# A change to a kernel

A Trainium2 kernel in raw Bass. Each change is traced through the code before it is run; then its result is given, and at the end why.

## The inputs

From the reference program:

~~~python
kernel_name = 'mk_vit_tower_postln_d1_tok_img256_r4_00bbb9'
~~~

The reference program's inputs, by name, type and shape:

~~~text
x: float32 [64, 64, 64, 1]
L0_tok_p_w: float32 [32, 3]
L0_tok_p_b: float32 [32]
L0_tok_fw: float32 [4, 2, 32, 32, 12, 12, 2]
L0_tok_w1_w: float32 [4, 32, 32]
L0_tok_w1_b: float32 [4, 32]
L0_tok_w2_w: float32 [4, 32, 32]
L0_tok_w2_b: float32 [4, 32]
L0_tok_q1_w: float32 [4, 32]
L0_tok_q1_b: float32 [4]
L0_tok_q2_w: float32 [1, 4]
L0_tok_q2_b: float32 [1]
L0_attn_Wq_comp: float32 [64, 64]
L0_attn_Wkv_comp: float32 [64, 64]
L0_attn_Wqc: float32 [64, 48]
L0_attn_Wqr: float32 [64, 16]
L0_attn_Wkc: float32 [64, 48]
L0_attn_Wkr: float32 [64, 16]
L0_attn_Wv: float32 [64, 64]
L0_ffn_router_w1: float32 [64, 32]
L0_ffn_router_b1: float32 [32]
L0_ffn_router_w2: float32 [32, 6]
L0_ffn_router_b2: float32 [6]
L0_ffn_expert_w1: float32 [6, 64, 64]
L0_ffn_expert_b1: float32 [6, 64]
L0_ffn_expert_w2: float32 [6, 64, 64]
L0_ffn_expert_b2: float32 [6, 64]
L0_ffn_expert_w3: float32 [6, 64, 64]
L0_ffn_expert_b3: float32 [6, 64]
~~~

## The kernel

This version passes the check below. Parts that the changes do not touch are left out, as marked.

~~~python
from contextlib import ExitStack
import numpy as np
import concourse.bass as bass
from concourse import mybir
F32 = mybir.dt.float32
F32R = mybir.dt.float32r
ALU = mybir.AluOpType
ACT = mybir.ActivationFunctionType
AX = mybir.AxisListType
B, S, C, L, NQ = 64, 64, 32, 4, 4
NKX, NKY = 24, 12
BP = B // 2
OG = C // 4
K6 = NKY // 2
PM = K6 * 2 * NKX
D, E, HID, RH = 64, 6, 64, 32
HR = 16
NEG = -3.0e38
LAYOUT = [("ident", 128), ("row_inv", 128), ("col_inv", 128), ("col_fwd", 64), ("row_fwd", 224),
          ("gx_part", 4), ("gy_row", 32), ("same", 16), ("rep", 128), ("pick_out", 128),
          ("gmodes", PM), ("quarter", 4), ("of_pair", BP),
          ("cos_q", 64), ("sin_q", 64), ("cos_k", 64), ("sin_k", 64), ("causal", 64), ("rank", 6), ("own", 16)]
AT = {}
for _name, _width in LAYOUT:
    AT[_name] = (sum(w for n, w in LAYOUT[:len(AT)]), _width)
NCONST = sum(w for _, w in LAYOUT)
def constants():
# ... lines 28 to 73 left out
    fields = np.stack([np.tile(grid[:, None], (1, S)), np.tile(grid[None], (S, 1)), np.ones((S, S))])
# ... lines 75 to 95 left out
    for n, m in (("cos", cos), ("sin", sin)):
        f[n + "_k"][:] = np.tile(m, (2, 1))
        f[n + "_q"][:] = np.tile(m, (2, 1)) / np.sqrt(D)
# ... lines 99 to 102 left out
SMALL = [("px", 32), ("q1T", 4), ("w2n", L * 32), ("comps", 8), ("q1b", 1), ("q2", 1), ("q2b", 1),
         ("b1", L), ("w2b", L), ("WqcT", 64), ("WkvcT", 64), ("Wq", 64), ("Wqs", 64),
         ("Wk", 64), ("Wks", 64), ("Wv", 64), ("rw1", 32), ("rw2", 6), ("rb1", 1), ("rb2", 6),
         ("eb1", 3), ("eb2", 3), ("eb3", D)]
SAT = {}
for _name, _width in SMALL:
    SAT[_name] = (sum(w for n, w in SMALL[:len(SAT)]), _width)
NSMALL = sum(w for _, w in SMALL)
def program(nc, x, fw, w12, pT, small, ew, const, out):
    with ExitStack() as ctx:
        def sb(name, *shape, dtype=F32):
            return ctx.enter_context(nc.sbuf_tensor(name, [128, *shape], dtype))
        def sem(name):
            return ctx.enter_context(nc.semaphore(name))
        ps = ctx.enter_context(nc.psum_tensor("ps", [128, 8, 512], F32))
        cs = sb("cs", NCONST)
        sm = sb("sm", NSMALL)
        def K(name):
            a, w = AT[name]
            return cs[:, a:a + w]
        def W(name):
            a, w = SAT[name]
            return sm[:, a:a + w]
        H = sb("H", BP, K6, 2, NKX)
        Z = sb("Z", K6, NKX, BP, 2)
        G = sb("G", BP, 2, 4, 32)
# ... lines 129 to 137 left out
        V = sb("V", 2, OG, 128, dtype=F32R)
        ci = sb("ci", 2, 128, dtype=F32R)
        R = sb("R", 2, 32, 2, OG, 2)
        RT = sb("RT", 2, 2, 4, 2, 64)
        US = sb("US", OG, 128)
        U = [sb(name, 2 * NKY, C, dtype=F32R) for name in ("u_first", "u_rest")]
        rf = sb("rf", 2, 224, dtype=F32R)
        XS = sb("XS", NKY, 2, C)
        XT = sb("XT", PM)
# ... lines 147 to 150 left out
        XN = R[:].rearrange("p a b c d e -> p (a b c d e)")
        UX = XN[:, 0:2 * NKY * BP].rearrange("p (m b) -> p m b", b=BP)
        XNT = RT[:].rearrange("p a b c d e -> p (a b c d e)")
        HC = Z1[:].rearrange("p a b c d -> p (a b c d)")[:, 0:PM]
        pb = Z1[:].rearrange("p a b c d -> p (a b c d)")[:, PM:PM + 128]
        PSEL = Z[:].rearrange("p a b c d -> p (a b c d)")[:, 0:BP * 128]
        load_s = sem("load_s")
        load_fw = sem("load_fw")
        load_w12 = sem("load_w12")
        load_p = sem("load_p")
        load_x = sem("load_x")
        load_xg = sem("load_xg")
        wr_zero = sem("wr_zero")
        w_neg = sem("w_neg")
        w1_neg = sem("w1_neg")
        setup_pe = sem("setup_pe")
        setup_dve = sem("setup_dve")
        q_cur = sem("q_cur")
        e_pe = sem("e_pe")
        e_act = sem("e_act"); e_dve = sem("e_dve")
        hc_ps = sem("hc_ps"); psel_ready = sem("psel_ready"); h0_ps = sem("h0_ps"); h0_sb = sem("h0_sb")
        g_init = sem("g_init")
        mix_pe = sem("mix_pe")
        z_act = sem("z_act"); z_dve = sem("z_dve")
        dc_ready = sem("dc_ready")
        h_whole = sem("h_whole")
        pe_w1 = sem("pe_w1"); pe_t = sem("pe_t"); pe_a = sem("pe_a"); pe_b = sem("pe_b")
        pe_c = sem("pe_c"); pe_tu = sem("pe_tu"); pe_d = sem("pe_d")
        pe_t2 = sem("pe_t2"); pe_w2 = sem("pe_w2"); pe_g = sem("pe_g")
        z1_re = sem("z1_re"); z1_im = sem("z1_im"); zt_0 = sem("zt_0"); zt_1 = sem("zt_1")
        v_first = sem("v_first"); v_rest = sem("v_rest")
        ci_first = sem("ci_first"); ci_rest = sem("ci_rest")
        r_ready = sem("r_ready"); us_ready = sem("us_ready"); rt_ready = sem("rt_ready"); u_first = sem("u_first"); u_rest = sem("u_rest")
        x_re = sem("x_re"); x_im = sem("x_im"); xt_ready = sem("xt_ready"); h_add = sem("h_add"); g_add = sem("g_add")
        stored = sem("stored")
        waited = sem("waited")
        tail_load = sem("tail_load")
        def r_part(h, q):
            return R[:].rearrange("p i g h o x -> p h o (i g) x")[:, h, 4 * q:4 * q + 4]
        def zt_copy(copy, half):
            src = ps[0:96, 4 + half, 0:384].rearrange("p (a g o) -> p g a o", g=2 * OG, o=2)
            return copy(Zt[0:96].rearrange("p g h a o -> p (g h) a o")[:, :, 12 * half:12 * half + 12, :], src)
        def u_parts(q, h):
            src = ps[:, 6 + q, :].rearrange("p (g h m) -> p g h m", g=4, h=2)[:, :, h, 0:48].rearrange("p g (o m) -> p g o m", o=2)
            return src, [u[:].rearrange("p m (g h o) -> p g h o m", g=OG, h=2)[:, 4 * q:4 * q + 4, h] for u in U]
        HB = (slice(0, 48), slice(64, 112))
        def xs_copy(copy, ri):
            return copy(XS[0:48, :, ri, :], ps[64 * ri:64 * ri + 48, 6, 0:384].rearrange("p (a c) -> p a c", c=C))
        block = ctx.enter_context(nc.Block())
        xg = x.rearrange("b (h t l z) (u y) o -> u z h l t b (y o)", h=2, t=8, l=2, u=2)
        Zf = Z[:].rearrange("p a b c d -> p (a b c d)")
        Hf = H[:].rearrange("p a b c d -> p (a b c d)")
        Ff = fws[:].rearrange("p a b c -> p (a b c)")
        NT = 16 * 128
        TOK, XTT, QT, KT = [Zf[:, NT * i:NT * i + NT] for i in range(4)]
        VT, PR, PT, Y1 = [Hf[:, NT * i:NT * i + NT] for i in range(4)]
        N1, N1T, T0, T1 = [Ff[:, NT * i:NT * i + NT] for i in range(4)]
        RHS = QT
        H1 = [KT[:, 512 * i:512 * i + 512] for i in range(3)]
        H2 = [VT[:, 512 * i:512 * i + 512] for i in range(3)]
        GP = PR[:, 0:1536]
        OUT = T0
# ... lines 213 to 229 left out
        T = {n: sem("t_" + n) for n in names}
        @block.sync
        def _(sp):
# ... lines 233 to 238 left out
            def layer_w12(l):
                for kyp in range(2):
                    for ri in range(2):
                        r = 64 * kyp + 32 * ri
                        sp.dma_start(w1c[r:r + 32, r:r + 32], w12[bass.ds(l, 1), 0, :, :].rearrange("a i o -> (a i) o")).then_inc(load_w12, 16)
                        sp.dma_start(w2c[r:r + 32, r:r + 32], w12[bass.ds(l, 1), 1, :, :].rearrange("a i o -> (a i) o")).then_inc(load_w12, 16)
            sp.dma_start(fws[:].rearrange("p a b c -> p (a b c)"), fw[0]).then_inc(load_fw, 16)
            layer_w12(0)
            with sp.Fori(0, L - 1) as l:
                sp.wait_ge(mix_pe, (l + 1) * 18)
                sp.dma_start(fws[:].rearrange("p a b c -> p (a b c)"), fw[bass.ds(l + 1, 1)].rearrange("a p n -> (a p) n")).then_inc(load_fw, 16)
                sp.wait_ge(pe_w2, (l + 1) * BP)
                layer_w12(l + 1)
            sp.wait_ge(mix_pe, L * 18)
            XG = fws[:].rearrange("p a b c -> p (a b c)")[:, 0:BP * 256].rearrange("p (b h l y) -> p h l b y", h=2, l=2, y=32)
# ... lines 254 to 261 left out
            for e in range(E):
                r, q = slice(64 * (e % 2), 64 * (e % 2) + 64), 128 * (e // 2) + 64 * (e % 2)
                sp.dma_start(ew2[r, q:q + 64], ew[r, 384 + 64 * (e // 2):448 + 64 * (e // 2)]).then_inc(T["t_load"], 16)
                sp.dma_start(ew3[r, q:q + 64], ew[r, 576 + 64 * (e // 2):640 + 64 * (e // 2)]).then_inc(T["t_load"], 16)
            sp.wait_ge(pe_g, L * BP)
            sp.dma_start(ew1, ew[:, 0:384]).then_inc(T["t_load"], 16)
            od = out.rearrange("(h p i) x d -> p i x h d", p=2, i=2)
# ... lines 269 to 276 left out
        def _(pe):
            mm = pe.matmul
            def own_wait():
                pe.sem_inc(waited, 1)
            pe.wait_ge(load_s, 32)
            for l in range(L):
# ... lines 283 to 327 left out
            def front(n, t):
                src = Z[:, :, :, bass.ds(t, 1), :]
                mm(ps[:, 4, 0:PM], w1c[:, :], src.rearrange("p k x a b -> p k (a b) x"), start=True, stop=True).then_inc(pe_w1, 1)
            def front_t(n):
                pe.wait_ge(z1_im, 4 * n + 4)
                for k in range(K6):
                    a = pe.transpose(ps[0:96, 4 + k // 3, 128 * (k % 3):128 * (k % 3) + 128],
                                     Z1[:, k].rearrange("p a b c -> p (a b c)"), K("ident"))
                a.then_inc(pe_t, 1)
            def front_a(n):
                pe.wait_ge(zt_0, n + 1)
                pe.wait_ge(zt_1, n + 1)
                for og in range(OG):
                    a = mm(ps[0:112, 4 + og // 4, 128 * (og % 4):128 * (og % 4) + 128],
                           Zt[0:96, og].rearrange("p h a b -> p (h a b)")[:, 0:112], K("row_inv")[0:96, :], start=True, stop=True)
                    if og % 4 == 3:
                        a.then_inc(pe_a, 1)
            def back1(n, q):
                for h in range(2):
                    pe.wait_ge(v_rest, 4 * n + 2 * q + h + 1)
                    if q == 1 and h == 1:
                        pe.wait_ge(g_add, n + 1)
                    for part in range(2):
                        a = mm(ps[:, 2 * q + h, :], ci[0:112, part, :],
                               V[0:112, h, 4 * q:4 * q + 4, :].rearrange("p a b -> p (a b)"), start=(part == 0), stop=(part == 1))
                    a.then_inc(pe_b, 1)
            def back2(n):
                pe.wait_ge(h_add, n + 1)
                for q in range(2):
                    pe.wait_ge(r_ready, 4 * n + 2 * q + 2)
                    own_wait()
                    for h in range(2):
                        a = mm(ps[64 * h:64 * h + 64, 6 + q, :], K("col_fwd"),
                               r_part(h, q), start=True, stop=True)
                    a.then_inc(pe_c, 1)
            def back3(n):
                for q in range(2):
                    pe.wait_ge(us_ready, 2 * n + q + 1)
                    for og in range(4):
                        a = pe.transpose(ps[:, 6 + q, 128 * og:128 * og + 112], US[0:112, 4 * q + og, :], K("ident")[0:112, 0:112])
                    a.then_inc(pe_tu, 1)
            def back4(n):
                pe.wait_ge(u_rest, 4 * n + 4)
                for j in range(2):
                    for f, u in ((0, 0), (1, 0), (0, 1)):
                        a = mm(ps[0:112, 6, 0:384], rf[:, f, 112 * j:112 * j + 112],
                               U[u][:, NKY * j:NKY * j + NKY, :].rearrange("p a b -> p (a b)"), start=(j == f == u == 0), stop=(j == 1 and u == 1))
                a.then_inc(pe_d, 1)
            def grow(n):
                pe.wait_ge(rt_ready, 2 * n + 2)
                for v in range(2):
                    for xt in range(4):
                        a = mm(ps[32 * xt:32 * xt + 32, 3, 0:256], qs[:, v].rearrange("p a b -> p (a b)"),
                               RT[:, :, :, xt, v, :], start=(v == 0), stop=(v == 1))
                a.then_inc(pe_g, 1)
            def back5(n):
                pe.wait_ge(x_re, n + 1)
                pe.wait_ge(x_im, n + 1)
                own_wait()
                xs = XS[0:48].rearrange("p (k a) b c -> p k (a b c)", a=2)
                for k in range(K6):
                    a = pe.transpose(ps[:, 7, 48 * k:48 * k + 48], xs[:, k], K("ident")[0:48, 0:48])
                a.then_inc(pe_t2, 1)
            def back6(n):
                pe.wait_ge(xt_ready, n + 1)
                mm(ps[:, 6, 0:PM], w2c[:, :], XT[:, :], start=True, stop=True).then_inc(pe_w2, 1)
            with pe.Fori(0, L) as l:
                pe.wait_ge(h_whole, l + 1)
                pe.wait_ge(load_fw, l * 16 + 16)
                pe.wait_ge(w_neg, l * 2 + 2)
                for m in range(18):
                    if m >= 4:
                        pe.wait_ge((z_act, z_dve)[m % 2], l * 9 + (m - 4) // 2 + 1)
                    own_wait()
                    for s in range(8):
                        k, kxi = divmod(8 * m + s, NKX)
                        for kyp in range(2):
                            r = slice(64 * kyp, 64 * kyp + 64)
                            a = mm(ps[r, m % 4, 64 * s:64 * s + 64], fws[r, 8 * m + s].rearrange("p a b -> p (a b)"),
                                   H[r, :, k, :, kxi], start=True, stop=True)
                    a.then_inc(mix_pe, 1)
                pe.wait_ge(z_act, l * 9 + 9)
                pe.wait_ge(z_dve, l * 9 + 9)
                pe.wait_ge(q_cur, l + 1)
                pe.wait_ge(ci_rest, 1)
                pe.wait_ge(load_w12, l * 128 + 128)
                pe.wait_ge(w1_neg, l * 2 + 2)
                front(l * BP, 0)
                front_t(l * BP)
                front_a(l * BP)
                back1(l * BP, 0)
                with pe.Fori(0, BP - 1) as t:
                    n = l * BP + t
                    back1(n, 1)
                    front(n + 1, t + 1)
                    back2(n)
                    front_t(n + 1)
                    back3(n)
                    front_a(n + 1)
                    back4(n)
                    grow(n)
                    back5(n)
                    back1(n + 1, 0)
                    back6(n)
                n = l * BP + (BP - 1)
                back1(n, 1)
                back2(n)
                back3(n)
                back4(n)
                grow(n)
                back5(n)
                back6(n)
            pe.wait_ge(h_whole, L + 1)
            pe.wait_ge(T["prep"], 5)
            g6 = G[:].rearrange("p (h r) i (a b) y -> p h r i a b y", r=2, a=2)
            for j in range(4):
                if j < 3:
                    pe.wait_ge(T["relu_p"], j + 1)
                else:
                    pe.wait_ge(T["relu_a"], 1)
                for bpp in range(2):
                    for xh in range(2):
                        r = 64 * bpp + 32 * xh
                        o = ps[r:r + 32, 4 + j, :].rearrange("p (h i z y) -> p h i z y", h=4, i=2, z=2)
                        for yh in range(2):
                            for xl in range(2):
                                a = mm(o[:, :, :, yh, :], fo[:, yh, xl, :], g6[:, 4 * j:4 * j + 4, bpp, :, xh, xl, :],
                                       start=(xl == 0), stop=(xl == 1))
                a.then_inc(T["h_ps"], 1)
            def turn(j, bank0, src, ready, done):
                pe.wait_ge(ready, j + 1)
                for k in range(4):
                    c = 512 * j + 128 * k
                    a = pe.transpose(ps[:, bank0 + j, 128 * k:128 * k + 128], src[:, c:c + 128], K("ident"))
                a.then_inc(done, 1)
            for j in range(4):
                turn(j, 0, TOK, T["h_sb"], T["xt_ps"])
            pe.wait_ge(T["xt_sb"], 4)
# ... lines 466 to 486 left out
            def values(j):
                pe.wait_ge(T["pt_sb"], j + 1)
                for k in range(4):
                    for i in range(2):
                        c = 512 * j + 128 * k + 64 * i
                        for p in range(2):
                            r = slice(64 * p, 64 * p + 64)
                            a = mm(ps[r, 4 + j, 128 * k + 64 * i:128 * k + 64 * i + 64], PT[r, c:c + 64], VT[r, c:c + 64], start=True, stop=True)
                a.then_inc(T["o_ps"], 1)
# ... lines 496 to 546 left out
        def _(act):
# ... lines 548 to 560 left out
            act.wait_ge(setup_dve, 2)
            cp(G[:].rearrange("p b i x y -> p (b i) (x y)"), S0[:].rearrange("p x y -> p (x y)").unsqueeze(1).to_broadcast([128, 2 * BP, 128])).then_inc(g_init, 1)
            act.wait_ge(load_fw, 16)
            for kyp in range(2):
                r = slice(64 * kyp + 32, 64 * kyp + 64)
                act.mul(fws[r, :, 0, :], fws[r, :, 0, :], -1.0).then_inc(w_neg, 1)
            def back_a(n):
                for q in range(2):
                    for h in range(2):
                        act.wait_ge(pe_b, 4 * n + 2 * q + h + 1)
                        act.activation(r_part(h, q), ps[:, 2 * q + h, :].rearrange("p (g a x) -> p g a x", g=4, x=2), ACT.Relu).then_inc(r_ready, 1)
            def back_b(n):
                for q in range(2):
                    act.wait_ge(pe_c, 2 * n + q + 1)
                    cp(US[:, 4 * q:4 * q + 4, :].rearrange("p a b -> p (a b)"), ps[:, 6 + q, :]).then_inc(us_ready, 1)
            def front_z(n):
                act.wait_ge(pe_t, n + 1)
                zt_copy(act.copy, 0).then_inc(zt_0, 1)
            def back_u(n):
                for q in range(2):
                    act.wait_ge(pe_tu, 2 * n + q + 1)
                    for h in range(2):
                        src, (first, rest) = u_parts(q, h)
                        cp(first, src).then_inc(u_first, 1)
            def front_v(n):
                for q in range(2):
                    act.wait_ge(pe_a, 2 * n + q + 1)
                    for h in range(2):
                        cp(V[HB[h], h, 4 * q:4 * q + 4, :].rearrange("p a b -> p (a b)"), ps[HB[h], 4 + q, :]).then_inc(v_first, 1)
            def back_c(n):
                act.wait_ge(pe_d, n + 1)
                xs_copy(act.copy, 1).then_inc(x_im, 1)
                act.wait_ge(pe_t2, n + 1)
                cp(XT[:, :], ps[:, 7, 0:PM]).then_inc(xt_ready, 1)
            with act.Fori(0, L) as l:
                for m in range(0, 18, 2):
                    act.wait_ge(mix_pe, l * 18 + m + 1)
                    cp(Z[:].rearrange("p a b c d -> p (a b c d)")[:, 512 * m:512 * m + 512], ps[:, m % 4, :]).then_inc(z_act, 1)
                front_z(l * BP)
                front_v(l * BP)
                with act.Fori(0, BP - 1) as t:
                    n = l * BP + t
                    back_a(n)
                    back_b(n)
                    front_z(n + 1)
                    back_u(n)
                    front_v(n + 1)
                    back_c(n)
                n = l * BP + (BP - 1)
                back_a(n)
                back_b(n)
                back_u(n)
                back_c(n)
            act.wait_ge(h_whole, L + 1)
            gf = G[:].rearrange("p a b c d -> p (a b c d)")
            act.wait_ge(T["relu_d"], 1)
            act.activation(gf[:, 6144:8192], gf[:, 6144:8192], ACT.Relu).then_inc(T["relu_a"], 1)
            for j in range(4):
                act.wait_ge(T["h_ps"], j + 1)
                act.activation(TOK[:, 512 * j:512 * j + 512], ps[:, 4 + j, :], ACT.Identity, bias=W("q2b")).then_inc(T["h_sb"], 1)
            for j in range(4):
                act.wait_ge(T["xt_ps"], j + 1)
                cp(XTT[:, 512 * j:512 * j + 512], ps[:, j, :]).then_inc(T["xt_sb"], 1)
            for j in range(4):
                act.wait_ge(T["v_ps"], j + 1)
                cp(VT[:, 512 * j:512 * j + 512], ps[:, j, :]).then_inc(T["v_sb"], 1)
            for j in range(4):
                act.wait_ge(T["s_sh"], j + 1)
                c = slice(512 * j, 512 * j + 512)
                act.activation(PR[:, c], T0[:, c], ACT.Exp).then_inc(T["p_exp"], 1)
            for j in range(4):
                act.wait_ge(T["pt_ps"], j + 1)
                cp(PT[:, 512 * j:512 * j + 512], ps[:, j, :]).then_inc(T["pt_sb"], 1)
            def ln_square(j):
                c = slice(512 * j, 512 * j + 512)
                act.wait_ge(T["ln_c"], j + 1)
                act.activation(T1[:, c], T0[:, c], ACT.Square).then_inc(T["ln_sq"], 1)
            def ln_root(j):
                g = slice(8 * j, 8 * j + 8)
                act.wait_ge(T["ln_v"], j + 1)
                act.activation(st[:, 2, g], st[:, 1, g], ACT.Sqrt).then_inc(T["ln_std"], 1)
# ... lines 642 to 652 left out
            def hidden(n):
                for p in range(3):
                    act.wait_ge(T["l1_ps"], 3 * n + p + 1)
                    act.activation(H1[p], ps[:, (3 * n + p) % 2, :], ACT.Relu, bias=W("eb1")[:, p:p + 1]).then_inc(T["l1_sb"], 1)
                for p in range(3):
                    act.wait_ge(T["l2_ps"], 3 * n + p + 1)
                    act.activation(H2[p], ps[:, 2 + (3 * n + p) % 2, :], ACT.Relu, bias=W("eb2")[:, p:p + 1]).then_inc(T["l2_sb"], 1)
# ... lines 660 to 675 left out
        def _(ve):
            chain = [0]
            step = sem("ve_step")
            def then(ins):
                chain[0] += 1
                ins.then_inc(step, 1)
                ve.wait_ge(step, chain[0])
# ... lines 683 to 686 left out
            ve.wait_ge(load_s, 32)
            cp(XT[0:32, 0:128].rearrange("p (a q) -> p a q", q=4), W("q1T")[0:32, :].unsqueeze(1).to_broadcast([32, 32, 4]))
            ve.wait_ge(ci_first, 1)
            tt(ci[:, 1, :], K("col_inv"), ci[:, 0, :], ALU.subtract)
# ... lines 691 to 694 left out
            for l in range(L):
                tt(qs_all[:, l].rearrange("p v m q -> p (v m) q"), ps[:, 1, 4 * l:4 * l + 4].unsqueeze(1).to_broadcast([128, 16, 4]),
                   K("same").unsqueeze(2).to_broadcast([128, 16, 4]), ALU.mult)
            ve.wait_ge(T["w_ps"], 1)
            ve.wait_ge(wr_zero, 1)
# ... lines 700 to 703 left out
            then(ve.reduce_sum(comp[:, 8:9], comp[:, 3:8], AX.X))
            then(tt(comp[:, 9:10], comp[:, 8:9], W("q1b"), ALU.add))
            then(ts(gxp[:, :], K("gx_part"), comp[:, 1:2], comp[:, 9:10], ALU.mult, ALU.add))
            for xr in range(4):
                a = ts(S0[:, xr, :], K("gy_row"), comp[:, 2:3], gxp[:, xr:xr + 1], ALU.mult, ALU.add)
            a.then_inc(setup_dve, 1)
            for j in range(2):
                ve.wait_ge(e_pe, 2 * j + 2)
                cp(XNT[:, 1024 * j + 512:1024 * j + 1024], ps[:, 2 * j + 1, :]).then_inc(e_dve, 1)
            ve.wait_ge(e_pe, 6)
            cp(US[:, 4:8, :].rearrange("p a b -> p (a b)"), ps[:, 5, :]).then_inc(e_dve, 1)
            dst = UX.rearrange("p m (j h k o) -> p j h k o m", j=2, h=2, o=2)
            for j in range(2):
                ve.wait_ge(e_pe, 7 + j)
                src = ps[:, 6 + j, :].rearrange("p (k h m) -> p k h m", k=4, h=2)
                for h in range(2):
                    a = cp(dst[:, j, h], src[:, :, h, 0:48].rearrange("p k (o m) -> p k o m", o=2))
            a.then_inc(e_dve, 1)
            ve.wait_ge(hc_ps, 1)
            cp(HC, ps[:, 4, 0:PM])
            ve.wait_ge(e_pe, 9)
            xs_copy(cp, 0).then_inc(e_dve, 1)
            then(tt(pb.rearrange("p (a c) -> p a c", a=4), K("quarter").unsqueeze(2).to_broadcast([128, 4, 32]),
                    W("px").unsqueeze(1).to_broadcast([128, 4, 32]), ALU.mult))
            for t in range(BP):
                a = ts(PSEL[:, 128 * t:128 * t + 128], pb, K("of_pair")[:, t:t + 1], None, ALU.mult)
            a.then_inc(psel_ready, 1)
            for t in range(BP):
                ve.wait_ge(h0_ps, t + 1)
                tt(H[:, t].rearrange("p a b c -> p (a b c)"), ps[:, t % 4, 0:PM], HC, ALU.add).then_inc(h0_sb, 1)
            ve.wait_ge(g_init, 1)
            ve.wait_ge(h0_sb, BP)
            ve.sem_inc(g_add, 1)
            ve.sem_inc(h_add, 1)
            ve.sem_inc(h_whole, 1)
            def z1(n):
                ve.wait_ge(pe_w1, n + 1)
                tt(Z1[:, :, 0].rearrange("p k i x -> p k (i x)"), ps[:, 4, 0:PM].rearrange("p (k m) -> p k m", k=K6),
                   dc[:].rearrange("p k i x -> p k (i x)"), ALU.add).then_inc(z1_re, 1)
                ve.wait_ge(z1_re, n + 1)
                for kyp in range(2):
                    j0, j1 = slice(64 * kyp, 64 * kyp + 32), slice(64 * kyp + 32, 64 * kyp + 64)
                    cp(Z1[j1, :, 1].rearrange("p k i x -> p k (i x)"), Z1[j0, :, 0].rearrange("p k i x -> p k (i x)")).then_inc(z1_im, 1)
                    ts(Z1[j0, :, 1].rearrange("p k i x -> p k (i x)"), Z1[j1, :, 0].rearrange("p k i x -> p k (i x)"),
                       -1.0, None, ALU.mult).then_inc(z1_im, 1)
            def turn_r(n, i):
                if i == 0:
                    ve.wait_ge(r_ready, 4 * n + 4)
                ve.transpose(RT[:, i].rearrange("p a b c d -> p (a b c d)"), R[:, i].rearrange("p a b c d -> p (a b c d)")).then_inc(rt_ready, 1)
            def front_z(n):
                ve.wait_ge(pe_t, n + 1)
                zt_copy(cp, 1).then_inc(zt_1, 1)
            def front_v(n, q, hs=(0, 1)):
                for h in hs:
                    ve.wait_ge(v_first, 4 * n + 2 * q + h + 1)
                    tt(V[HB[1 - h], h, 4 * q:4 * q + 4, :].rearrange("p a b -> p (a b)"), ps[HB[h], 4 + q, :],
                       V[HB[h], h, 4 * q:4 * q + 4, :].rearrange("p a b -> p (a b)"), ALU.subtract).then_inc(v_rest, 1)
            def back_u(n):
                for q in range(2):
                    ve.wait_ge(u_first, 4 * n + 2 * q + 2)
                    for h in range(2):
                        src, (first, rest) = u_parts(q, h)
                        tt(rest, src, first, ALU.subtract).then_inc(u_rest, 1)
            def back_x(n):
                ve.wait_ge(pe_d, n + 1)
                xs_copy(cp, 0).then_inc(x_re, 1)
            def back_g(n, t):
                ve.wait_ge(pe_g, n + 1)
                gd = G[:, bass.ds(t, 1)].rearrange("p a i x y -> p (a i x y)")
                tt(gd, gd, ps[:, 3, 0:256], ALU.add).then_inc(g_add, 1)
            def back_h(n, t):
                ve.wait_ge(pe_w2, n + 1)
                hd = H[:, bass.ds(t, 1)].rearrange("p a k i x -> p (a k i x)")
                tt(hd, hd, ps[:, 6, 0:PM], ALU.add).then_inc(h_add, 1)
            with ve.Fori(0, L) as l:
                ve.wait_ge(h_whole, l + 1)
                ts(dc[:, 0, :, 0], W("b1")[:, bass.ds(l, 1)].to_broadcast([128, 2]), float(S), None, ALU.mult).then_inc(dc_ready, 1)
                for m in range(1, 18, 2):
                    ve.wait_ge(mix_pe, l * 18 + m + 1)
                    cp(Z[:].rearrange("p a b c d -> p (a b c d)")[:, 512 * m:512 * m + 512], ps[:, m % 4, :]).then_inc(z_dve, 1)
                ve.wait_ge(dc_ready, l + 1)
                z1(l * BP)
                front_z(l * BP)
                front_v(l * BP, 0)
                front_v(l * BP, 1)
                with ve.Fori(0, BP - 1) as t:
                    n = l * BP + t
                    z1(n + 1)
                    turn_r(n, 0)
                    front_z(n + 1)
                    back_u(n)
                    turn_r(n, 1)
                    front_v(n + 1, 0, (0,))
                    back_x(n)
                    front_v(n + 1, 0, (1,))
                    back_g(n, t)
                    front_v(n + 1, 1)
                    back_h(n, t)
                n = l * BP + (BP - 1)
                turn_r(n, 0)
                turn_r(n, 1)
                back_u(n)
                back_x(n)
                back_g(n, BP - 1)
                back_h(n, BP - 1)
                ve.wait_ge(h_add, l * BP + BP + 1)
                hdc = H[0:32, :, 0, :, 0]
                ve.scalar_tensor_tensor(out=hdc, in0=W("w2b")[0:32, bass.ds(l, 1)].unsqueeze(2).to_broadcast([32, BP, 2]), scalar=float(S), in1=hdc,
                                        op0=ALU.mult, op1=ALU.add).then_inc(h_whole, 1)
            ve.wait_ge(h_whole, L + 1)
            gf = G[:].rearrange("p a b c d -> p (a b c d)")
            ve.wait_ge(load_xg, 16 * 64)
            c = slice(6144, 8192)
            ve.scalar_tensor_tensor(out=gf[:, c], in0=Ff[:, c], scalar=comp[:, 0:1], in1=gf[:, c], op0=ALU.mult, op1=ALU.add).then_inc(T["relu_d"], 1)
            b8 = [128, 8, 64]
            for j in range(4):
                c = slice(512 * j, 512 * j + 512)
                for w in range(4):
                    dst = (QT, T0, KT, T1)[w][:, c].rearrange("p (a b) -> p a b", b=64)
                    ve.wait_ge(T["qk_ps"], 4 * j + w + 1)
                    tt(dst, ps[:, 4 * (j % 2) + w, :].rearrange("p (a b) -> p a b", b=64),
                       K(("cos_q", "sin_q", "cos_k", "sin_k")[w]).unsqueeze(1).to_broadcast(b8), ALU.mult).then_inc(T["qk_mul"], 1)
            ve.wait_ge(T["qk_sb"], 8)
            for j in range(4):
                c = slice(512 * j, 512 * j + 512)
                t0 = T0[:, c].rearrange("p (a b) -> p a b", b=64)
                ve.wait_ge(T["s_ps"], j + 1)
                then(tt(t0, ps[:, 4 + j, :].rearrange("p (a b) -> p a b", b=64), K("causal").unsqueeze(1).to_broadcast(b8), ALU.add))
                then(ve.reduce_max(st[:, 0, 8 * j:8 * j + 8], t0, AX.X))
                tt(t0, t0, st[:, 0, 8 * j:8 * j + 8].unsqueeze(2).to_broadcast(b8), ALU.subtract).then_inc(T["s_sh"], 1)
            for j in range(4):
                c = slice(512 * j, 512 * j + 512)
                pj = PR[:, c].rearrange("p (a b) -> p a b", b=64)
                ve.wait_ge(T["p_exp"], j + 1)
                then(ve.reduce_sum(st[:, 1, 8 * j:8 * j + 8], pj, AX.X))
                then(ve.reciprocal(st[:, 2, 8 * j:8 * j + 8], st[:, 1, 8 * j:8 * j + 8]))
                tt(pj, pj, st[:, 2, 8 * j:8 * j + 8].unsqueeze(2).to_broadcast(b8), ALU.mult).then_inc(T["p_sb"], 1)
            def norm_1(j):
                c, g = slice(512 * j, 512 * j + 512), slice(8 * j, 8 * j + 8)
                y3, t3 = [v[:, c].rearrange("p (a b) -> p a b", b=64) for v in (Y1, T0)]
                ve.wait_ge(T["o_ps"], j + 1)
                then(tt(Y1[:, c], ps[:, 4 + j, :], TOK[:, c], ALU.add))
                then(ve.reduce_sum(st[:, 0, g], y3, AX.X))
                then(ts(st[:, 0, g], st[:, 0, g], 1.0 / D, None, ALU.mult))
                tt(t3, y3, st[:, 0, g].unsqueeze(2).to_broadcast(b8), ALU.subtract).then_inc(T["ln_c"], 1)
            def norm_2(j):
                g = slice(8 * j, 8 * j + 8)
                ve.wait_ge(T["ln_sq"], j + 1)
                then(ve.reduce_sum(st[:, 1, g], T1[:, 512 * j:512 * j + 512].rearrange("p (a b) -> p a b", b=64), AX.X))
                ts(st[:, 1, g], st[:, 1, g], 1.0 / D, 1e-5, ALU.mult, ALU.add).then_inc(T["ln_v"], 1)
            def norm_3(j):
                c, g = slice(512 * j, 512 * j + 512), slice(8 * j, 8 * j + 8)
                n3, t3 = [v[:, c].rearrange("p (a b) -> p a b", b=64) for v in (N1, T0)]
                ve.wait_ge(T["ln_std"], j + 1)
                then(ve.reciprocal(st[:, 3, g], st[:, 2, g]))
                tt(n3, t3, st[:, 3, g].unsqueeze(2).to_broadcast(b8), ALU.mult).then_inc(T["n1_sb"], 1)
            norm_1(0)
            norm_1(1)
# ... lines 862 to 873 left out
            def per_token(v):
                return v.unsqueeze(2).to_broadcast(b6)
            rank = K("rank").unsqueeze(1).to_broadcast(b6)
            ve.wait_ge(T["lg_ps"], 1)
            then(tt(lg, ps[:, 7, 0:192].rearrange("p (a b) -> p a b", b=E), W("rb2").unsqueeze(1).to_broadcast(b6), ALU.add))
            then(ve.reduce_max(gm[:, 0], lg, AX.X))
            tt(lg, lg, per_token(gm[:, 0]), ALU.subtract).then_inc(T["lg_sh"], 1)
            ve.wait_ge(T["lg_exp"], 1)
            then(ve.reduce_sum(gm[:, 0], ex, AX.X))
            then(ve.reciprocal(gm[:, 1], gm[:, 0]))
            then(tt(pr, ex, per_token(gm[:, 1]), ALU.mult))
            def pick(p, best, sel):
                then(ve.reduce_max(best, p, AX.X))
                then(tt(tmp, p, per_token(best), ALU.is_equal))
                then(tt(tmp, tmp, rank, ALU.mult))
                then(ve.reduce_max(gm[:, 5], tmp, AX.X))
                then(tt(sel, tmp, per_token(gm[:, 5]), ALU.is_equal))
            pick(pr, gm[:, 0], sel1)
            then(ve.scalar_tensor_tensor(out=pr, in0=sel1, scalar=-2.0, in1=pr, op0=ALU.mult, op1=ALU.add))
            pick(pr, gm[:, 1], sel2)
            tt(gm[:, 2], gm[:, 1], gm[:, 0], ALU.subtract).then_inc(T["g_dif"], 1)
            ve.wait_ge(T["g_exp"], 1)
            then(ts(gm[:, 4], gm[:, 3], 1.0, None, ALU.add))
            then(ve.reciprocal(gm[:, 4], gm[:, 4]))
            then(tt(gm[:, 5], gm[:, 3], gm[:, 4], ALU.mult))
            then(tt(sel1, sel1, per_token(gm[:, 4]), ALU.mult))
            then(tt(sel2, sel2, per_token(gm[:, 5]), ALU.mult))
            tt(lg, sel1, sel2, ALU.add).then_inc(T["gate"], 1)
            ve.wait_ge(T["gate"], 1)
            gate = lg.rearrange("p (h i) e -> p h i e", i=2)
            for k in range(4):
                c = slice(512 * k, 512 * k + 512)
                ve.wait_ge(T["nb_ps"], k + 1)
                a = tt(N1[:, c], N1[:, c], ps[:, 7, :], ALU.add).then_inc(T["nb_sb"], 1)
            n1v = N1.rearrange("p (h i d) -> p h i d", i=2, d=D)
            y1v = Y1.rearrange("p (h i d) -> p h i d", i=2, d=D)
# ... lines 910 to 912 left out
            def out_3(n):
                i, j = n // 4, n % 4
                ve.wait_ge(T["lo_std"], n + 1)
                then(ve.reciprocal(so[:, 3, n], so[:, 2, n]))
                tt(ov[:, 4 * j:4 * j + 4, i], y1v[:, 4 * j:4 * j + 4, i], so[:, 3, n].unsqueeze(2).to_broadcast(b4), ALU.mult).then_inc(T["y_sb"], 1)
            for n in range(8):
                i, j = n // 4, n % 4
                for p in range(3):
                    ve.wait_ge(T["l3_ps"], 3 * n + p + 1)
                    pv = ps[:, 4 + p, :].rearrange("p (h e d) -> p e h d", e=2, d=D)
                    for e in range(2):
                        a = tt(gp[:, 2 * p + e], pv[:, e], gate[:, 4 * j:4 * j + 4, i, 2 * p + e].unsqueeze(2).to_broadcast([128, 4, 64]), ALU.mult)
                    a.then_inc(T["l3_rd"], 1)
                ve.wait_ge(T["l3_rd"], 3 * n + 3)
# ... lines 927 to 929 left out
                then(ve.reduce_sum(yv, gp.rearrange("p e h d -> p h d e"), AX.X))
                then(tt(yv, yv, n1v[:, 4 * j:4 * j + 4, i], ALU.add))
                then(ve.reduce_sum(so[:, 0, n], yv, AX.X))
                then(ts(so[:, 0, n], so[:, 0, n], 1.0 / D, None, ALU.mult))
                then(tt(yv, yv, so[:, 0, n].unsqueeze(2).to_broadcast(b4), ALU.subtract))
                then(tt(sq, yv, yv, ALU.mult))
                then(ve.reduce_sum(so[:, 1, n], sq, AX.X))
                ts(so[:, 1, n], so[:, 1, n], 1.0 / D, 1e-5, ALU.mult, ALU.add).then_inc(T["lo_v"], 1)
                if n >= 2:
                    out_3(n - 2)
# ... lines 940 to 942 left out
        def _(po):
            po.memset(w1c[:], 0.0)
            po.memset(w2c[:], 0.0)
            po.memset(wb[:], 0.0)
            po.memset(wr1[:], 0.0)
            po.memset(wr2[:], 0.0)
            po.memset(pbd[:], 0.0).then_inc(wr_zero, 1)
            po.wait_ge(wr_zero, 1)
            po.wait_ge(load_s, 32)
            po.tensor_scalar(fo[:].rearrange("p a b c -> p (a b c)"), K("pick_out"), W("q2"), None, ALU.mult).then_inc(T["prep"], 1)
            for i in range(2):
                r = slice(64 * i, 64 * i + 64)
                po.wait_ge(T["prep"], 2 * i + 1)
                po.tensor_copy(wr1[r, 32 * i:32 * i + 32], W("rw1")[r, :]).then_inc(T["prep"], 1)
                po.wait_ge(T["prep"], 2 * i + 2)
                po.tensor_copy(wr2[32 * i:32 * i + 32, i, :], W("rw2")[32 * i:32 * i + 32, :]).then_inc(T["prep"], 1)
            po.wait_ge(T["prep"], 5)
            def layer_w1_q(l):
                po.wait_ge(load_w12, l * 128 + 128)
                po.sem_inc(waited, 1)
                for kyp in range(2):
                    r = slice(64 * kyp + 32, 64 * kyp + 64)
                    po.tensor_scalar(w1c[r, :], w1c[r, :], -1.0, None, ALU.mult).then_inc(w1_neg, 1)
                    po.wait_ge(w1_neg, l * 2 + kyp + 1)
                    po.sem_inc(waited, 1)
                po.wait_ge(h_whole, l + 1)
                po.sem_inc(waited, 1)
                po.tensor_copy(qs[:].rearrange("p a b c -> p (a b c)"), qs_all[:, bass.ds(l, 1)].rearrange("p a b c d -> p (a b c d)")).then_inc(q_cur, 1)
                po.wait_ge(q_cur, l + 1)
                po.sem_inc(waited, 1)
            layer_w1_q(0)
            with po.Fori(1, L) as l:
                po.wait_ge(load_fw, l * 16 + 16)
                po.sem_inc(waited, 1)
                for kyp in range(2):
                    r = slice(64 * kyp + 32, 64 * kyp + 64)
                    po.tensor_scalar(fws[r, :, 0, :], fws[r, :, 0, :], -1.0, None, ALU.mult).then_inc(w_neg, 1)
                    po.wait_ge(w_neg, l * 2 + kyp + 1)
                    po.sem_inc(waited, 1)
                layer_w1_q(l)
            po.wait_ge(mix_pe, L * 18)
            po.memset(Ff[:, 4 * NT:4 * NT + 768], 0.0).then_inc(T["zero"], 1)
            gf = G[:].rearrange("p a b c d -> p (a b c d)")
            po.wait_ge(load_xg, 16 * 64)
            for j in range(3):
                c = slice(2048 * j, 2048 * j + 2048)
                po.tensor_scalar(Ff[:, c], Ff[:, c], comp[:, 0:1], None, ALU.mult).then_inc(T["relu_x"], 1)
                po.wait_ge(T["relu_x"], 2 * j + 1)
                po.wait_ge(g_add, (L - 1) * BP + 8 * (j + 1) + 1)
                po.tensor_tensor(gf[:, c], gf[:, c], Ff[:, c], ALU.add).then_inc(T["relu_x"], 1)
                po.wait_ge(T["relu_x"], 2 * j + 2)
                po.tensor_scalar(gf[:, c], gf[:, c], 0.0, None, ALU.max).then_inc(T["relu_p"], 1)
            po.wait_ge(h_whole, L + 1)
            po.tensor_tensor(EB3.rearrange("p (g d) -> p g d", d=D), W("eb3")[0:96, :].unsqueeze(1).to_broadcast([96, 16, D]),
                             K("own")[0:96, :].unsqueeze(2).to_broadcast([96, 16, D]), ALU.mult).then_inc(T["eb3_rdy"], 1)
            po.wait_ge(T["eb3_rdy"], 1)
            for j in range(4):
                c = slice(512 * j, 512 * j + 512)
                po.wait_ge(T["qk_mul"], 4 * j + 2)
                po.tensor_tensor(QT[:, c], QT[:, c], T0[:, c], ALU.add).then_inc(T["qk_sb"], 1)
                po.wait_ge(T["qk_mul"], 4 * j + 4)
                po.tensor_tensor(KT[:, c], KT[:, c], T1[:, c], ALU.add).then_inc(T["qk_sb"], 1)
def kernel(**inputs):
    import concourse.bacc as bacc
    from concourse.bass_utils import run_bass_kernel_spmd as run
    a = {k: np.asarray(v) for k, v in inputs.items()}
    t = {k[7:]: v for k, v in a.items() if k.startswith("L0_tok_")}
    at = {k[8:]: v for k, v in a.items() if k.startswith("L0_attn_")}
    ff = {k[7:]: v for k, v in a.items() if k.startswith("L0_ffn_")}
    w = t["fw"].transpose(0, 5, 2, 1, 4, 6, 3).reshape(L, 2, K6, C, 2 * 12, 2, C)
    w = w.transpose(0, 1, 3, 2, 4, 5, 6)
    fw = np.stack([w, w[:, :, :, :, :, ::-1]], 2).reshape(L, 128, K6 * NKX * 2 * C)
    w12 = np.stack([t["w1_w"].transpose(0, 2, 1), t["w2_w"].transpose(0, 2, 1)], 1)
    pT = np.concatenate([t["p_w"].T[1:], t["p_b"][None]], 0)
    small = np.zeros((128, NSMALL), np.float32)
    def put(name, v, r0=0):
        c, width = SAT[name]
        v = np.asarray(v).reshape(-1, width)
        small[r0:r0 + v.shape[0], c:c + width] = v
    put("px", np.tile(t["p_w"][:, 0], (128, 1)))
# ... lines 1023 to 1025 left out
    put("q1b", np.tile(t["q1_b"], 32))
    put("q2", np.tile(t["q2_w"][0], 32))
    put("q2b", np.tile(t["q2_b"], 128))
    put("b1", t["w1_b"].T)
    put("w2b", t["w2_b"].T)
    put("WqcT", at["Wq_comp"].T)
    put("WkvcT", at["Wkv_comp"].T)
# ... lines 1033 to 1041 left out
    put("rb2", np.tile(ff["router_b2"], (128, 1)))
    put("eb1", ff["expert_b1"].reshape(3, 128).T)
    put("eb2", ff["expert_b2"].reshape(3, 128).T)
    put("eb3", np.tile(ff["expert_b3"], (16, 1)))
    e1 = np.tile(ff["expert_w1"].transpose(1, 0, 2).reshape(D, E * HID), (2, 1))
# ... lines 1047 to 1052 left out
    for name, v in arrays.items():
        v = np.ascontiguousarray(v)
        maps["in_" + name] = v
        args.append(nc.dram_tensor("in_" + name, v.shape, mybir.dt.from_np(v.dtype), kind="ExternalInput").ap())
    o = nc.dram_tensor("out_0", (B, S, S), F32, kind="ExternalOutput").ap()
# ... lines 1058 to 1061 left out
~~~

## The check

Each version is built for the chip and then run in the instruction-level simulator with its race detector on. The run must end, and the outputs must be finite and agree with the reference within bounds. A version can fail by a data race, a semaphore race, a deadlock, NaN or inf, wrong values, a read of memory that it has not written, or a refusal by the build. The simulator fills memory that was never written with NaN and refuses most reads of bytes that still belong to an earlier tile.

## Change 1, to the kernel above

~~~diff
--- before.py
+++ after.py
@@ -173,7 +173,6 @@
         mix_pe = sem("mix_pe")
         z_act = sem("z_act"); z_dve = sem("z_dve")
         dc_ready = sem("dc_ready")
-        h_whole = sem("h_whole")
         pe_w1 = sem("pe_w1"); pe_t = sem("pe_t"); pe_a = sem("pe_a"); pe_b = sem("pe_b")
         pe_c = sem("pe_c"); pe_tu = sem("pe_tu"); pe_d = sem("pe_d")
         pe_t2 = sem("pe_t2"); pe_w2 = sem("pe_w2"); pe_g = sem("pe_g")
@@ -373,13 +372,14 @@
                         a = mm(ps[0:112, 6, 0:384], rf[:, f, 112 * j:112 * j + 112],
                                U[u][:, NKY * j:NKY * j + NKY, :].rearrange("p a b -> p (a b)"), start=(j == f == u == 0), stop=(j == 1 and u == 1))
                 a.then_inc(pe_d, 1)
-            def grow(n):
+            def grow(n, vs=(0, 1)):
                 pe.wait_ge(rt_ready, 2 * n + 2)
-                for v in range(2):
+                for v in vs:
                     for xt in range(4):
                         a = mm(ps[32 * xt:32 * xt + 32, 3, 0:256], qs[:, v].rearrange("p a b -> p (a b)"),
                                RT[:, :, :, xt, v, :], start=(v == 0), stop=(v == 1))
-                a.then_inc(pe_g, 1)
+                if v == 1:
+                    a.then_inc(pe_g, 1)
             def back5(n):
                 pe.wait_ge(x_re, n + 1)
                 pe.wait_ge(x_im, n + 1)
@@ -392,10 +392,12 @@
                 pe.wait_ge(xt_ready, n + 1)
                 mm(ps[:, 6, 0:PM], w2c[:, :], XT[:, :], start=True, stop=True).then_inc(pe_w2, 1)
             with pe.Fori(0, L) as l:
-                pe.wait_ge(h_whole, l + 1)
+                pe.wait_ge(h_add, l * BP + 1)
                 pe.wait_ge(load_fw, l * 16 + 16)
                 pe.wait_ge(w_neg, l * 2 + 2)
                 for m in range(18):
+                    if m == 3:
+                        pe.wait_ge(g_add, l * BP + 1)
                     if m >= 4:
                         pe.wait_ge((z_act, z_dve)[m % 2], l * 9 + (m - 4) // 2 + 1)
                     own_wait()
@@ -434,10 +436,11 @@
                 back2(n)
                 back3(n)
                 back4(n)
-                grow(n)
                 back5(n)
+                grow(n, (0,))
                 back6(n)
-            pe.wait_ge(h_whole, L + 1)
+                grow(n, (1,))
+            pe.wait_ge(h_add, L * BP + 1)
             pe.wait_ge(T["prep"], 5)
             g6 = G[:].rearrange("p (h r) i (a b) y -> p h r i a b y", r=2, a=2)
             for j in range(4):
@@ -611,7 +614,7 @@
                 back_b(n)
                 back_u(n)
                 back_c(n)
-            act.wait_ge(h_whole, L + 1)
+            act.wait_ge(h_add, L * BP + 1)
             gf = G[:].rearrange("p a b c d -> p (a b c d)")
             act.wait_ge(T["relu_d"], 1)
             act.activation(gf[:, 6144:8192], gf[:, 6144:8192], ACT.Relu).then_inc(T["relu_a"], 1)
@@ -735,7 +738,6 @@
             ve.wait_ge(h0_sb, BP)
             ve.sem_inc(g_add, 1)
             ve.sem_inc(h_add, 1)
-            ve.sem_inc(h_whole, 1)
             def z1(n):
                 ve.wait_ge(pe_w1, n + 1)
                 tt(Z1[:, :, 0].rearrange("p k i x -> p k (i x)"), ps[:, 4, 0:PM].rearrange("p (k m) -> p k m", k=K6),
@@ -776,12 +778,15 @@
                 hd = H[:, bass.ds(t, 1)].rearrange("p a k i x -> p (a k i x)")
                 tt(hd, hd, ps[:, 6, 0:PM], ALU.add).then_inc(h_add, 1)
             with ve.Fori(0, L) as l:
-                ve.wait_ge(h_whole, l + 1)
+                ve.wait_ge(h_add, l * BP + 1)
                 ts(dc[:, 0, :, 0], W("b1")[:, bass.ds(l, 1)].to_broadcast([128, 2]), float(S), None, ALU.mult).then_inc(dc_ready, 1)
                 for m in range(1, 18, 2):
                     ve.wait_ge(mix_pe, l * 18 + m + 1)
                     cp(Z[:].rearrange("p a b c d -> p (a b c d)")[:, 512 * m:512 * m + 512], ps[:, m % 4, :]).then_inc(z_dve, 1)
-                ve.wait_ge(dc_ready, l + 1)
+                hdc = H[0:32, :, 0, :, 0]
+                ve.scalar_tensor_tensor(out=hdc, in0=W("w2b")[0:32, bass.ds(l, 1)].unsqueeze(2).to_broadcast([32, BP, 2]), scalar=float(S), in1=hdc,
+                                        op0=ALU.mult, op1=ALU.add).then_inc(dc_ready, 1)
+                ve.wait_ge(dc_ready, 2 * l + 2)
                 z1(l * BP)
                 front_z(l * BP)
                 front_v(l * BP, 0)
@@ -801,16 +806,12 @@
                     back_h(n, t)
                 n = l * BP + (BP - 1)
                 turn_r(n, 0)
-                turn_r(n, 1)
                 back_u(n)
                 back_x(n)
+                turn_r(n, 1)
+                back_h(n, BP - 1)
                 back_g(n, BP - 1)
-                back_h(n, BP - 1)
-                ve.wait_ge(h_add, l * BP + BP + 1)
-                hdc = H[0:32, :, 0, :, 0]
-                ve.scalar_tensor_tensor(out=hdc, in0=W("w2b")[0:32, bass.ds(l, 1)].unsqueeze(2).to_broadcast([32, BP, 2]), scalar=float(S), in1=hdc,
-                                        op0=ALU.mult, op1=ALU.add).then_inc(h_whole, 1)
-            ve.wait_ge(h_whole, L + 1)
+            ve.wait_ge(h_add, L * BP + 1)
             gf = G[:].rearrange("p a b c d -> p (a b c d)")
             ve.wait_ge(load_xg, 16 * 64)
             c = slice(6144, 8192)
@@ -965,7 +966,7 @@
                     po.tensor_scalar(w1c[r, :], w1c[r, :], -1.0, None, ALU.mult).then_inc(w1_neg, 1)
                     po.wait_ge(w1_neg, l * 2 + kyp + 1)
                     po.sem_inc(waited, 1)
-                po.wait_ge(h_whole, l + 1)
+                po.wait_ge(g_add, l * BP + 1)
                 po.sem_inc(waited, 1)
                 po.tensor_copy(qs[:].rearrange("p a b c -> p (a b c)"), qs_all[:, bass.ds(l, 1)].rearrange("p a b c d -> p (a b c d)")).then_inc(q_cur, 1)
                 po.wait_ge(q_cur, l + 1)
@@ -992,7 +993,7 @@
                 po.tensor_tensor(gf[:, c], gf[:, c], Ff[:, c], ALU.add).then_inc(T["relu_x"], 1)
                 po.wait_ge(T["relu_x"], 2 * j + 2)
                 po.tensor_scalar(gf[:, c], gf[:, c], 0.0, None, ALU.max).then_inc(T["relu_p"], 1)
-            po.wait_ge(h_whole, L + 1)
+            po.wait_ge(h_add, L * BP + 1)
             po.tensor_tensor(EB3.rearrange("p (g d) -> p g d", d=D), W("eb3")[0:96, :].unsqueeze(1).to_broadcast([96, 16, D]),
                              K("own")[0:96, :].unsqueeze(2).to_broadcast([96, 16, D]), ALU.mult).then_inc(T["eb3_rdy"], 1)
             po.wait_ge(T["eb3_rdy"], 1)
~~~

### Trace

**Step 1. The hunks.**
- Semaphore list: `h_whole` goes.
- `grow(n, vs=(0, 1))`: PSUM bank 3, qs, RT; `pe_g` is raised only when the last v is 1.
- PE layer head: waits `h_add >= l*BP + 1`. At m == 3 it waits `g_add >= l*BP + 1`.
- PE last trip: back5, grow v=0, back6, grow v=1, touching banks 3, 6, 7. The tail wait becomes `h_add >= L*BP + 1`.
- ACT tail wait: the same replacement.
- DVE start: the `h_whole` increment goes.
- DVE layer head: the `hdc` update of H moves here and raises `dc_ready`, so the wait is now `2 * l + 2`.
- DVE last trip: back_u, back_x, turn_r 1, back_h, back_g. The tail waits on `h_add`.
- Pool: `qs` waits on `g_add`; EB3 waits on `h_add >= L*BP + 1`.

**Step 2. Does `h_add` reach the new values, and no earlier?** With BP = 32 and L = 4, the start gives 1 and each `back_h` adds 1. Layer 0 needs 1, layer 1 needs 33, layer 3 needs 97 and the tail needs 129. Layer l starts at exactly 1 + 32l after all earlier `back_h`. All increments come from DVE in order, so a value names one instruction. `g_add` runs the same way, with 1, 33 and so on to 129. No printed line still uses `h_whole`. Some lines are left out, and nothing is assumed of them.

**Step 3. Can the moved `hdc` update overwrite H while the mix reads it?** It writes H[0:32, :, 0, :, 0], which the mix reads at m = 0, s = 0. DVE has by then passed `ve.wait_ge(mix_pe, l * 18 + m + 1)` with m = 17, which is l*18 + 18, so all mix matmuls are complete. Before that, `h_add >= l*BP + 1` orders the previous layer's `back_h` writes before the read of `hdc`. The later `back_h` reads those bytes after `ve.wait_ge(dc_ready, 2 * l + 2)`: two increments per layer, values 2, 4, 6, 8. The bias now lands before the layer's additions instead of after them, but before the next mix either way, so the sum agrees to rounding. Operands are the same as before. This one is sound.

**Step 4. Does splitting `grow` spoil the accumulation in bank 3?** v=0 has `start=True` in four quadrants, one per xt at 32*xt. v=1 adds with `start=False`. Between them back6 writes bank 6, and the Trainium skill's PSUM page keeps a start's clearing to its own bank and quadrants. `vs=(0,)` leaves v = 0, so there is no increment; `vs=(1,)` and the default raise `pe_g` once. The count stays one per pair. Earlier contents of bank 3 from back1 were read by ACT before back2 passed `r_ready` 4n+4. The group is intact.

**Step 5. Does the last trip deadlock?** DVE: turn_r 0, back_u (u_first), back_x (pe_d), turn_r 1, back_h (pe_w2), back_g (pe_g). PE: back4 raises pe_d; back5 waits x_re and x_im; grow v=0 waits `rt_ready` 2n+2, which turn_r 1 gives after back_x; back6 waits xt_ready from ACT after pe_t2; grow v=1 then raises pe_g. Every wait is met by something earlier in this chain, so there is no cycle.

**Step 6. R and RT around the later turn_r 1.** For layers 0 to 2, the next writer of R is ACT's back_a in the next layer, after `pe_b`, which follows grow's `rt_ready` wait on PE. There the next writer of RT waits on `r_ready` for a later n, hence on matmuls issued after grow; matmuls complete in program order. Ordered on both sides.

**Step 7. Banks and qs at the layer boundary.** Mix m = 0, 1, 2 write banks 0 to 2, whose ACT reads were covered by back2's `r_ready` waits. Bank 3 may still be under `back_g`; the wait at m == 3 closes that. Bank 6 is not touched before `h_add` says back_h has read it. Pool rewrites qs after `g_add >= l*BP + 1`, which implies the last `pe_g`, so grow has read it.

**Step 8. What did the old tail wait also cover?** The removed DVE lines were `ve.wait_ge(h_add, l * BP + BP + 1)` after back_g then back_h, plus the `h_whole` wait. Since back_h followed back_g on DVE, `h_add` at 129 implied that back_g(31) had completed. Now the order is `back_h(n, BP - 1)` and then `back_g(n, BP - 1)`, and the next lines are `ve.wait_ge(h_add, L * BP + 1)` and `ve.wait_ge(load_xg, 16 * 64)`. Value 129 comes from back_h, issued before back_g. Does anything else make DVE wait for `g_add` 129?

**Step 9. Who reads G next?** G has 2*4*32 = 256 elements per pair and 8192 in all. Pair 31 is 7936 to 8191, written in place by `tt(gd, gd, ps[:, 3, 0:256], ALU.add).then_inc(g_add, 1)`. The tail's `scalar_tensor_tensor` has `c = slice(6144, 8192)` with in1 and out both `gf[:, c]`: pairs 24 to 31. So it reads and writes what the instruction just before it wrote. `load_xg` counts DMAs into fws; the printed part shows those behind `mix_pe` L*18, reached at the start of the last layer, and says nothing of back_g. Lines 254 to 261 are left out, so a further wait in them is not visible.

**Step 10. Is queue order on DVE enough?** The Trainium skill's VectorE page states that the drain between two vector instructions does not make a same-engine read after write safe: the tail of a tile just written was measured stale without a semaphore. Pair 31 is the tail of the region here. The kernel itself guards such pairs with `then`, or with self waits such as `ve.wait_ge(T["l3_rd"], 3 * n + 3)` and `ve.wait_ge(z1_re, n + 1)`. Pairs 24 to 30 were completed under later waits, for example the `h_add` one itself. Only pair 31 is open, on every run, as back_g and the reader are neighbours with no wait on back_g.

**Step 11. The other tail readers.** Pool's additions cover pairs 0 to 23, and wait `g_add` up to 96 + 24 + 1 = 121. ACT's Relu waits on `relu_d`, and PE on `relu_a`; both follow the unguarded read, so they inherit its order. EB3's location is left out and not judged.

**Step 12. Weighing.** Layer-boundary waits, the bias move and the split accumulation hold. The fault is the swapped back_h and back_g in front of a tail wait that counts only `h_add`: G[7936:8192] is written by back_g and then read and rewritten by the next vector instruction with no ordering on completion. The expected first failure is a reported data race on G in SBUF. What could save it is an unseen wait behind `load_xg`, which seems unlikely.

Verdict before the run: it fails with a data race (chance of passing: 7 in 100).

### Result

The version failed with a data race.

~~~text
RaceCondition: Single-core race (core 0)
READ(G) without proper synchronization with prior op WRITE(G) which is DVE instruction #2571, but this READ is only synchronized with DVE instructions through #2570.
Prior Instruction I-2262 : DVE TensorTensor wait:S[pe_g]>=R[DVE_tmp_2254] out=[dt.float32@G_set+7936:[[8192, 128], [1, 256]]] in=[dt.float32@G_set+7936:[[8192, 128], [1, 256]], dt.float32@ps_set+1536:[[4096, 128], [1, 256]]] op=AluOpType.add  update:S[g_add]++1
Current Instruction I-2267 : DVE TensorScalarPtr wait:S[load_xg]>=1024 out=[dt.float32@G_set+6144:[[8192, 128], [1, 2048]]] in=[dt.float32@fws_set+6144:[[9216, 128], [1, 2048]], dt.float32@comp_set:[[12, 128], [1, 1]], dt.float32@G_set+6144:[[8192, 128], [1, 2048]]] op0=AluOpType.mult reverse0=False op1=AluOpType.add reverse1=False apply_transpose=False is_tensor_scalar_addr=False is_scalar_tensor_tensor=True is_tensor_tensor_scan=False negate_second_output=False  update:S[t_relu_d]++1
~~~

## Trying a fix

Steps 8 to 10 found it: #2571 is back_g's write at G+7936, the READ at G+6144 is the tail's, and #2570, back_h, is all that `h_add` 129 covers. Both DVE's tail and Pool's EB3 wait lost back_g's completion; `g_add` 129 restores it.

~~~diff
--- before.py
+++ after.py
@@ -813,4 +813,5 @@
                 back_g(n, BP - 1)
             ve.wait_ge(h_add, L * BP + 1)
+            ve.wait_ge(g_add, L * BP + 1)
             gf = G[:].rearrange("p a b c d -> p (a b c d)")
             ve.wait_ge(load_xg, 16 * 64)
@@ -995,4 +996,5 @@
                 po.tensor_scalar(gf[:, c], gf[:, c], 0.0, None, ALU.max).then_inc(T["relu_p"], 1)
             po.wait_ge(h_add, L * BP + 1)
+            po.wait_ge(g_add, L * BP + 1)
             po.tensor_tensor(EB3.rearrange("p (g d) -> p g d", d=D), W("eb3")[0:96, :].unsqueeze(1).to_broadcast([96, 16, D]),
                              K("own")[0:96, :].unsqueeze(2).to_broadcast([96, 16, D]), ALU.mult).then_inc(T["eb3_rdy"], 1)
~~~

`g_add` ends at 1 + 4*32 = 129, raised by back_g before either new wait can block it, so no cycle or miscount arises. On Pool, 129 also implies `pe_g` after grow's second half, covering RT if EB3 likely lies there. PE and ACT touch pairs 24 to 31 only behind `relu_d`. The residual risk is a second fault at the layer boundary or in the unseen lines. Chance of passing: 88 in 100.

The patched version passed the check.

The patched version passed, which bears out the DVE wait as a cure; it was not run on a chip. The reorder stays; the tail's start now waits for back_g. The Pool wait adds order that guards no printed hazard: it rests on a guess at EB3's place and was not tested alone. The forecast's "only behind `relu_d`" holds for the tail; ACT's `g_init` copy writes all of G earlier.

## Why change 1 failed

The rule, from the message and the VectorE page: issue order on the Vector queue does not make a same-engine read after write safe; a wait on the writer's increment does. Before the change `back_g` stood ahead of `back_h`, so the DVE's own `h_add` and `h_whole` waits covered both.

Harm on a chip is unsettled and not run. The page measured stale data when the reader begins on the tail just written; here 1,792 elements per partition precede G[7936].

The trace in hindsight. Steps 8 to 10 decided it, and they hold. Step 9 rested on left-out lines 254 to 261; the result settles that doubt, since the reader's `load_xg` wait gave no order with `back_g`. The sound findings of steps 3 to 7 agree with the patched version, which keeps those edits and passes. Step 11 left the place of EB3 open; the patched version adds a `g_add` wait there, so its pass does not show whether that wait was needed. No second fault was named.

To carry over. When two instructions on one engine swap places before a wait that counts only one of them, check which memory the other one wrote and whether any later instruction, on that engine or on another that relied on the same wait, touches it without a wait that still covers that write.
